# A change to a kernel

A Trainium2 kernel in raw Bass. Each change is traced through the code before it is run; then its result is given, and at the end why.

## The inputs

The reference program's inputs, by name, type and shape:

~~~text
L0_attn_x: float32 [2, 1024, 128]
L0_attn_Wq: float32 [128, 128]
L0_attn_Wk: float32 [128, 128]
L0_attn_Wv: float32 [128, 128]
L0_attn_Wo: float32 [128, 128]
L0_attn_W_down_kv: float32 [128, 32]
L0_attn_W_up_k: float32 [32, 128]
L0_attn_W_up_v: float32 [32, 128]
L0_ffn_router_w: float32 [128, 8]
L0_ffn_w1: float32 [8, 128, 512]
L0_ffn_w2: float32 [8, 512, 128]
L1_attn_attn_norm_w: float32 [128]
L1_attn_Wq: float32 [128, 1024]
L1_attn_Wk: float32 [128, 1024]
L1_attn_Wv: float32 [128, 1024]
L1_attn_Wo: float32 [1024, 128]
L1_attn_attn_out_norm_w: float32 [128]
L1_attn_mlp_norm_w: float32 [128]
L1_attn_Wgate: float32 [128, 512]
L1_attn_Wup: float32 [128, 512]
L1_attn_Wdown: float32 [512, 128]
L1_ffn_router_w: float32 [8, 128]
L1_ffn_wg: float32 [8, 128, 512]
L1_ffn_wu: float32 [8, 128, 512]
L1_ffn_wd: float32 [8, 512, 128]
~~~

## The kernel

This version passes the check below. Parts that the changes do not touch are left out, as marked.

~~~python
from contextlib import ExitStack
import numpy as np
import concourse.bass as bass
from concourse import mybir
ALU = mybir.AluOpType
ACT = mybir.ActivationFunctionType
AX = mybir.AxisListType.X
F32 = mybir.dt.float32
BF16 = mybir.dt.bfloat16
I32 = mybir.dt.int32
P = 128
B, S, D = 2, 1024, 128
T = B * S
NT = T // P
# ... lines 15 to 17 left out
GH = 4
# ... lines 19 to 23 left out
NPART = 3
# ... lines 25 to 32 left out
def load_rows(eng, dram, stack, group, half, side, a, k, loaded):
    at = (a * NPART + k) * HD
    rows = dram["parts"][side, half, (a, k)[side], group, :, :, :]
    eng.dma_start(stack[at:at + HD, half, side, :, :], rows.rearrange("h r t -> r h t")).then_inc(loaded, 16)
LOADS = 2 * NPART * NPART
def host_constants():
# ... lines 39 to 44 left out
    rest = np.where(u > 0, np.exp(2 * c * u.astype(np.float32)), 1.0).astype(np.float32)
    ident = np.eye(P, dtype=np.float32)
    before = (p[:, None] < p[None, :]).astype(np.float32)
    return {
        "c_ramp": np.ascontiguousarray(np.broadcast_to(ramp[None], (P, 2, S))),
        "c_bound": bound, "c_rest": rest, "c_ident": ident, "c_before": before,
# ... lines 51 to 60 stand in the diff
    }
def tools(nc, ctx, last=False):
    stage = nc.next_id()
    taken = []
    def zero():
        numbers = sorted(s.num for s in taken)
        begin = 0
        for n in range(1, len(numbers) + 1):
            if n == len(numbers) or numbers[n] != numbers[n - 1] + 1:
                nc.sync.sem_clear(range(numbers[begin], numbers[n - 1] + 1))
                begin = n
    if not last:
        ctx.callback(zero)
    def sb(name, shape, dt=F32):
        return ctx.enter_context(nc.sbuf_tensor(f"{name}_{stage}", shape, dt))
    def ps(name, shape, dt=F32):
        return ctx.enter_context(nc.psum_tensor(f"{name}_{stage}", shape, dt))
    def sem(name):
        taken.append(ctx.enter_context(nc.semaphore(f"{name}_{stage}")))
        return taken[-1]
# ... lines 81 to 88 left out
    def __init__(self, k, turn=0):
        self.k, self.turn = k, turn
# ... lines 91 to 93 left out
def attention(nc, mem, dram, io):
    with ExitStack() as ctx:
        sb, ps, sem = tools(nc, ctx)
        NU = SB * GH + SB // 2
        HALF = S // 2
        NA = SB * GH * 2
# ... lines 100 to 117 left out
        rest, ident, v_src, o_src = mem["rest"], mem["ident"], mem["v_src"], mem["o_src"]
# ... lines 119 to 125 left out
        spare = stack[2][:, :, :, :, :].rearrange("p a b h t -> p (a b h t)")
# ... lines 127 to 137 left out
        bank = [score[0][:, 0:HALF], score[0][:, HALF:S], score[1][:, 0:HALF], score[1][:, HALF:S],
                out_ps[:, 0:HALF], out_ps[:, HALF:S], row[:, 0, :], row[:, 1, :]]
# ... lines 140 to 149 left out
        stored = [sem(f"stored{b}") for b in range(B)]
        squared, reached, summed, judged, settled = (sem(n) for n in ("squared", "reached", "summed", "judged", "settled"))
# ... lines 152 to 178 left out
        for n, (kind, tile, h) in enumerate(units):
# ... lines 180 to 200 left out
        orders = {(begin, early): merge(begin, early) for begin in (0, EARLY) for early in (0, EARLY)}
# ... lines 202 to 718 left out
def attention_general(nc, mem, dram, io):
    with ExitStack() as ctx:
        sb, ps, sem = tools(nc, ctx)
# ... lines 722 to 725 left out
        top, neg, denom, inv = (sb(n, [P, 1]) for n in ("top", "neg", "denom", "inv"))
        score, turned_ps, out_ps = ps("score", [P, S]), ps("turned", [P, S]), ps("out", [P, HD])
        loaded, tables, set_up, scored, steps, maxed, exped, turned, t_copied, weighted, done = (
            sem(n) for n in ("loaded", "tables", "set_up", "scored", "steps", "maxed", "exped", "turned", "t_copied",
                             "weighted", "done"))
        ident, v_src, o_src = mem["ident"], mem["v_src"], mem["o_src"]
# ... lines 732 to 748 left out
        def _(sp):
            with general(sp):
                sp.dma_start(bound[:, :], io["c_bound"]).then_inc(tables, 16)
                sp.wait_ge(tables, 16)
                with sp.Fori(0, NG) as g:
                  with sp.Fori(0, GH) as h:
                    hold(sp, done, g * (GH * SB) + h * SB + 1)
                    for a in range(NPART):
                        sp.dma_start(queries[a * NPART * HD:(a + 1) * NPART * HD, :],
                                     parts[0, 0, a, g, h, :, :].unsqueeze(0).to_broadcast([NPART, HD, S])).then_inc(loaded, 16)
                        for k in range(NPART):
                            at = (a * NPART + k) * HD
# ... lines 761 to 791 left out
        def _(dve):
            def body(g, h, shift, n):
                base = n * STEPS
                def step(k, ins):
                    ins.then_inc(steps, 1)
                    hold(dve, steps, base + k)
                hold(dve, scored, n + 1)
                dve.tensor_copy(raw[:, :], score[:, :]).then_inc(steps, 1)
                def at(table):
# ... lines 801 to 815 left out
                dve.tensor_scalar(o_heads[:, g, h, (SB - 1) - shift, :], out_ps[:, :], inv[:, 0:1], None, ALU.mult).then_inc(done, 1)
            with general(dve):
# ... lines 818 to 820 left out
                dve.sem_inc(done, 1)
# ... lines 822 to 833 left out
def attention_output(nc, mem, io):
    with ExitStack() as ctx:
        sb, ps, sem = tools(nc, ctx)
# ... lines 837 to 841 left out
        stat_steps = sem("stat_steps")
        ident, o_src, x, y = mem["ident"], mem["o_src"], mem["x_tok"], mem["y"]
        block = ctx.enter_context(nc.Block())
        @block.sync
# ... lines 846 to 859 stand in the diff
            for c in range(NT // 4 + 1):
# ... lines 861 to 896 left out
def layer_norm(nc, mem):
    with ExitStack() as ctx:
        sb, ps, sem = tools(nc, ctx)
        mv = mem["mv"]
        var, std, inv = sb("var", [P, NT]), sb("std", [P, NT]), sb("inv", [P, NT])
        bank = [ps(f"norm_ps{i}", [P, 512]) for i in range(4)]
        steps, var_in, std_in, normed = sem("ln_steps"), sem("var_in"), sem("std_in"), sem("normed")
        turned, copied = sem("ln_turned"), sem("ln_copied")
        x, x_t, y, ident = mem["x_tok"], mem["x_t"], mem["y"], mem["ident"]
        block = ctx.enter_context(nc.Block())
        @block.vector
        def _(dve):
            step = Steps(dve, steps)
            dve.tensor_scalar(var[:, :], mv[:, :, 1], EPS, None, ALU.add).then_inc(var_in, 1)
            dve.wait_ge(std_in, 1)
            step(dve.reciprocal(inv[:, :], std[:, :]))
            for t in range(NT):
                dve.tensor_scalar(x[:, t, :], y[:, t, :], mv[:, t, 0:1], inv[:, t:t + 1],
                                  ALU.subtract, ALU.mult).then_inc(normed, 1)
        @block.scalar
        def _(act):
            act.wait_ge(var_in, 1)
            act.activation(std[:, :], var[:, :], ACT.Sqrt).then_inc(std_in, 1)
# ... lines 920 to 923 left out
        def _(pe):
            for t in range(NT):
                pe.wait_ge(normed, t + 1)
                last = pe.transpose(bank[t // 4][:, t % 4 * P:t % 4 * P + P], x[:, t, :], ident[:, :])
                if t % 4 == 3:
                    last.then_inc(turned, 1)
E = 8
# ... lines 931 to 962 stand in the diff
    names = expert_names(layer)
    up, down, loaded = mem["up_w"], mem["down_w"], mem[f"weights_in{layer}"]
    for j, name in enumerate(names[:-1]):
        sp.dma_start(up[:, j, :, :], io[f"L{layer}_ffn_{name}"].rearrange("e d f -> d e f")).then_inc(loaded, 16)
    sp.dma_start(down[:, :, :], io[f"L{layer}_ffn_{names[-1]}"].rearrange("e (c p) d -> p (e c) d", p=P)).then_inc(loaded, 16)
def mixture(nc, mem, io, layer, weight_name=None, out=None):
    K = 1 + layer
    cap = (C0, C1)[layer]
# ... lines 971 to 990 stand in the diff
            return sb(name, [P, NT, E], dt)
        router = mem["router0"] if layer == 0 else sb("router", [P, 32])
        before, ones, alike = sb("before", [P, P], BF16), sb("ones", [P, P], BF16), sb("alike", [P, P], BF16)
        order, starts = mem["order"], mem["starts"]
        logit_t = sb("logit_t", [P, 512])
        e_x, same, ranked, left = cube("e_x"), cube("same"), cube("ranked"), cube("left")
        pick = [cube(f"pick{k}") for k in range(K)]
        picked_b = cube("picked_b", BF16)
        place, prod = cube("place"), cube("prod")
        kept = cube("kept")
        mx, mx2, denom, inv, prob1, prob2, tie = (sb(n, [P, NT]) for n in ("mx", "mx2", "denom", "inv", "prob1", "prob2", "tie"))
        out_at = [sb(f"out_at{k}", [P, NT]) for k in range(K)]
# ... lines 1003 to 1005 left out
        at_column, at_tile = mem["v_src"][:, :, :, :].rearrange(
# ... lines 1007 to 1015 stand in the diff
        rows_out = sb("rows_out", [P, tiles_e, D])
        weight, weight_t, above = cube("weight"), sb("weight_t", [P, P]), cube("above", BF16)
# ... lines 1018 to 1038 stand in the diff
        folding = weight_folding(sb, sem, xturn_ps, [up_ps[i][0] for i in range(2)]) if layer == 0 else None
        logit_ps, turn_ps = xturn_ps[0], xturn_ps[1][:, :].rearrange("p (j c e) -> p j c e", j=4, c=4)
        place_ps = [up_ps[n][0][:, 0:NT * E].rearrange("p (t e) -> p t e", e=E) for n in range(2)]
        weight_ps, count_ps = down_ps[0][:, 0:P], down_ps[1][:, 0:4]
        bound_ps = down_ps[0][:, P:2 * P].rearrange("p (t e) -> p t e", e=E)
        owner_ps = down_ps[1][:, P:P + 2 * tiles_e].rearrange("p (k t) -> p k t", k=2)
        tables_set, stored = sem("rt_tables"), sem("rt_stored")
# ... lines 1046 to 1056 stand in the diff
            sem(n) for n in ("router_in", "logits_in", "weight_in", "weight_out", "bound_in", "bound_out"))
        above_in = sem("above_in")
        turned = sem("rt_turned")
        x, x_t, ident = mem["x_tok"], mem["x_t"], mem["ident"]
        block = ctx.enter_context(nc.Block())
        logit = turn_ps[:, :, :, 0:E].rearrange("p j c e -> p c j e")
# ... lines 1063 to 1065 left out
        def _(pe):
            pe.wait_ge(mem["route_in"], ROUTE_LOADS)
            pe.wait_ge(mem["router_set"], 1)
            if layer == 1:
                pe.transpose(bound_ps[:, 0, :], mem["router_e"][:, :], ident[0:E, 0:E]).then_inc(turned, 1)
# ... lines 1071 to 1087 left out
            if layer == 1:
                pe.wait_ge(weight_in, 1)
                pe.transpose(weight_ps[:, :], weight[:, :, :], ident[:, :]).then_inc(weight_out, 1)
# ... lines 1091 to 1094 left out
                pe.transpose(bound_ps[:, :, :], bound_t[:, :], ident[:, :]).then_inc(bound_out, 1)
# ... lines 1096 to 1105 left out
            for v in range(NV):
                if v % 8 == 0:
                    pe.wait_ge(columns_in, v // 8 + 1)
# ... lines 1109 to 1157 stand in the diff
                for t in range(NT):
                    c = t // 4
# ... lines 1160 to 1167 left out
        def _(act):
# ... lines 1169 to 1171 left out
            act.activation(e_x[:, :, :], left[:, :, :], ACT.Exp).then_inc(exped, 1)
            act.wait_ge(tiles_in, 1)
            act.activation(visitor[:, :, 1, :], at_tile[:, :, :], ACT.Copy, scale=mem["column"][:, 0:1]).then_inc(visits_in, 1)
            for n in range(E * FC):
                e, c = n // FC, n % FC
# ... lines 1177 to 1183 stand in the diff
                        act.wait_ge(h_in, n - 1)
                    act.activation(acted[:, n % 2, :], up_ps[n % 2][0][:, 0:cap], ACT.Silu).then_inc(acted_in, 1)
# ... lines 1186 to 1197 stand in the diff
            def normalise(n, to, tiles, done):
                for t in tiles:
                    act.activation(to[:, t, :], y[:, t, :], ACT.Identity, bias=shift[:, n, t:t + 1],
                                   scale=inv_n[:, n, t:t + 1]).then_inc(done, 1)
# ... lines 1202 to 1209 stand in the diff
                def copy_turned(c):
                    act.wait_ge(n_turned, c + 1)
                    act.copy(mem["h_t"][:, c * 512:(c + 1) * 512], norm_ps[c % 2][:, :]).then_inc(n_copied, 1)
                for c in range(NT // 4):
                    root(c)
                    act.wait_ge(shift_in, c + 1)
# ... lines 1216 to 1219 left out
        def wide(a):
            return a.unsqueeze(2).to_broadcast([P, NT, E])
# ... lines 1222 to 1224 left out
        def _(dve):
            step = Steps(dve, steps)
            if layer == 1:
                dve.memset(router[:, E:32], 0.0).then_inc(router_in, 1)
                dve.wait_ge(turned, 1)
                dve.tensor_copy(router[:, 0:E], bound_ps[:, 0, :]).then_inc(router_in, 1)
# ... lines 1231 to 1242 left out
            if layer == 1:
# ... lines 1244 to 1250 left out
                step(dve.reciprocal(inv[:, :], denom[:, :]))
                step(dve.tensor_tensor(prob1[:, :], prob1[:, :], inv[:, :], ALU.mult),
                     dve.tensor_tensor(prob2[:, :], prob2[:, :], inv[:, :], ALU.mult))
                step(dve.tensor_tensor(prod[:, :, :], pick[0][:, :, :], wide(prob1[:, :]), ALU.mult),
                     dve.tensor_tensor(left[:, :, :], pick[1][:, :, :], wide(prob2[:, :]), ALU.mult))
# ... lines 1256 to 1261 stand in the diff
                for n in range(BITS // 2):
                    step(dve.tensor_tensor(cand[:, :], found[:, :].to_broadcast([P, 4]), mem["bits"][:, n, :], ALU.bitwise_or))
# ... lines 1264 to 1272 left out
                dve.tensor_copy(bound_t[:, :], found[:, :].bitcast(F32).to_broadcast([P, P])).then_inc(bound_in, 1)
                dve.wait_ge(bound_out, 1)
                dve.tensor_tensor(picked_b[:, :, :], weight[:, :, :], bound_ps[:, :, :], ALU.is_equal).then_inc(cum_in, 1)
                dve.tensor_tensor(above[:, :, :], weight[:, :, :], bound_ps[:, :, :], ALU.is_gt).then_inc(above_in, 1)
# ... lines 1277 to 1279 left out
                step(dve.scalar_tensor_tensor(fit[:, :, :], place_ps[0][:, :, :], float(cap), picked_b[:, :, :], ALU.is_lt, ALU.mult))
                step(dve.tensor_tensor(picked_b[:, :, :], fit[:, :, :], above[:, :, :], ALU.add))
                dve.sem_inc(cum_in, 1)
                step(dve.scalar_tensor_tensor(kept[:, :, :], picked_b[:, :, :], -far, starts[:, 1, :, :], ALU.mult, ALU.add))
                dve.wait_ge(cum_out, 2)
# ... lines 1285 to 1298 stand in the diff
            step(dve.tensor_copy(slot_f[:, :, :], slot[:, 1:3, :]), dve.tensor_copy(slot_b[:, :], slot[:, 1, :]))
            dve.sem_inc(slots_in, 1)
            step(dve.tensor_tensor(at_tile[:, :, :], mem["place"][:, 0:tiles_e].unsqueeze(1).to_broadcast([P, NV, tiles_e]),
                                   slot_f[:, 1, :].unsqueeze(2).to_broadcast([P, NV, tiles_e]), ALU.is_equal))
            dve.sem_inc(tiles_in, 1)
            dve.tensor_tensor(visitor[:, :, 0, :], at_tile[:, :, :], mem["visit"][:, 0:NV, 0:tiles_e], ALU.mult).then_inc(visits_in, 1)
            dve.wait_ge(tables_set, 4)
            for v in range(0, NV, 8):
# ... lines 1307 to 1361 stand in the diff
                if layer == 0:
                    last = dve.tensor_scalar(var[:, 1, of], mem["mv"][:, of, 1], 1.0 + EPS, EPS * EPS, ALU.mult, ALU.add)
                last.then_inc(var_in, 1)
            def shifts(c):
                of = slice(4 * c, 4 * c + 4)
                dve.wait_ge(std_in, c + 1)
                step_y(dve.reciprocal(inv_n[:, :, of], std[:, :, of]))
# ... lines 1369 to 1375 stand in the diff
                spread(c)
            shifts(NT // 4 - 1)
            for t in range(NT - 2, NT):
                if layer == 1:
                    dve.tensor_scalar(x[:, t, :], y[:, t, :], mem["mv"][:, t, 0:1], inv_n[:, 0, t:t + 1],
                                      ALU.subtract, ALU.mult).then_inc(normed, 1)
# ... lines 1382 to 1385 left out
        def _(pool):
            pool.memset(ones[:, :], 1.0).then_inc(tables_set, 1)
            pool.tensor_copy(before[:, :], mem["before_f"][:, :]).then_inc(tables_set, 1)
# ... lines 1389 to 1410 stand in the diff
                        pool.wait_ge(raw_normed, t + 2)
                    else:
                        pool.wait_ge(raw_normed2, 2)
                    pool.tensor_tensor(mem["h_tok"][:, t:t + 2, :], mem["h_tok"][:, t:t + 2, :],
                                       w_row[:, :].unsqueeze(1).to_broadcast([P, 2, D]), ALU.mult).then_inc(weighed, 1)
# ... lines 1416 to 1432 stand in the diff
                    sp.dma_start(out.rearrange("b (t p) d -> p (b t) d", p=P)[:, 4 * c:4 * c + 4, :],
                                 x[:, 4 * c:4 * c + 4, :]).then_inc(out_stored, 16)
                sp.wait_ge(out_stored, 16 * (NT // 4))
# ... lines 1436 to 1438 left out
HC = P // 2
def rms_norm(nc, mem, io, weight):
    with ExitStack() as ctx:
        sb, ps, sem = tools(nc, ctx)
        w_row = sb("w_row", [P, D])
        square, mean, std, inv = (sb(n, [P, NT]) for n in ("square", "mean", "std", "inv"))
        bank = [ps(f"rms_ps{i}", [P, 512]) for i in range(4)]
        loaded, steps, var_in, std_in, normed, turned, copied = (
            sem(n) for n in ("rms_loaded", "rms_steps", "rms_var", "rms_std", "rms_normed", "rms_turned", "rms_copied"))
        y, h_tok, h_t, ident, mv = mem["y"], mem["h_tok"], mem["h_t"], mem["ident"], mem["mv"]
        block = ctx.enter_context(nc.Block())
        @block.sync
        def _(sp):
            sp.dma_start(w_row[:, :], io[weight].rearrange("(a d) -> a d", a=1).to_broadcast([P, D])).then_inc(loaded, 16)
            sp.wait_ge(loaded, 16)
        @block.vector
        def _(dve):
# ... lines 1456 to 1458 left out
            dve.tensor_tensor(mean[:, :], square[:, :], mv[:, :, 1], ALU.add).then_inc(var_in, 1)
            dve.wait_ge(std_in, 1)
# ... lines 1461 to 1528 left out
def linear_attention(nc, mem, io):
    with ExitStack() as ctx:
        sb, ps, sem = tools(nc, ctx)
        sums = [sb(f"sums{i}", [P, D]) for i in range(2)]
# ... lines 1533 to 1538 left out
        mean, std, inv = sb("o_mean", [P, 2, H1]), sb("o_std", [P, 2, H1]), sb("o_inv", [P, 2, H1])
# ... lines 1540 to 1556 left out
        def _(sp):
            sp.dma_start(causal[:, :], io["c_causal"]).then_inc(loaded, 16)
            sp.dma_start(mem["w_gate"][:, :], io["L1_attn_Wgate"]).then_inc(mem["mlp_in"], 16)
# ... lines 1560 to 1566 stand in the diff
            for c in range(NT // 4):
                of = slice(4 * c, 4 * c + 4)
                scale, shift = (mem[n][:, 0, of].unsqueeze(2).to_broadcast([P, 4, D]) for n in ("norm_scale", "norm_shift"))
                pool.tensor_tensor(x[:, of, :], y[:, of, :], scale, ALU.mult).then_inc(x_scaled, 1)
                pool.wait_ge(x_scaled, c + 1)
                pool.tensor_tensor(x[:, of, :], x[:, of, :], shift, ALU.add).then_inc(x_in, 1)
        @block.tensor
        def _(pe):
# ... lines 1575 to 1585 left out
            def attend(n):
                pe.wait_ge(q_copied, 2 * n + 2)
                for part in range(2):
                    at = n * P + part * HC
# ... lines 1590 to 1704 left out
def gated_mlp(nc, mem, io):
    FC = F0 // P
    with ExitStack() as ctx:
        sb, ps, sem = tools(nc, ctx)
        w_gate, w_up, w_down = mem["w_gate"], mem["w_up"], mem["w_down"]
        acted, hidden = sb("acted1", [P, 2, 512]), sb("hidden1", [P, 2, FC, 512])
        up_ps = [[ps(f"gu_ps{i}{j}", [P, 512]) for j in range(2)] for i in range(2)]
        down_ps = [ps(f"dn_ps{i}", [P, 4, D]) for i in range(2)]
        upped, acted_in, h_in, downed, added = (sem(n) for n in ("m_upped", "m_acted", "m_h", "m_downed", "m_added"))
        stat_steps = sem("stat_steps")
# ... lines 1715 to 1719 left out
        def _(pe):
            pe.wait_ge(mem["mlp_in"], 48)
            def down(b):
                pe.wait_ge(h_in, (b + 1) * FC)
                if b >= 2:
                    pe.wait_ge(added, b - 1)
                for k in range(4):
                    for c in range(FC):
                        last = pe.matmul(down_ps[b % 2][:, k, :], hidden[:, b % 2, c, k * P:(k + 1) * P], w_down[:, c, :],
                                         start=(c == 0), stop=(c == FC - 1))
                last.then_inc(downed, 1)
# ... lines 1731 to 1743 left out
        def _(act):
            for n in range(NB * FC):
                act.wait_ge(upped, n + 1)
                if n >= 2:
                    act.wait_ge(h_in, n - 1)
                act.activation(acted[:, n % 2, :], up_ps[n % 2][0][:, :], ACT.Silu).then_inc(acted_in, 1)
        @block.vector
        def _(dve):
            step = Steps(dve, stat_steps)
            dve.tensor_tensor(y[:, :, :], y[:, :, :], x[:, :, :], ALU.add).then_inc(around, 1)
            dve.wait_ge(around, 1)
            for b in range(NB + 1):
                if b < NB:
                    for c in range(FC):
                        n = b * FC + c
                        dve.wait_ge(acted_in, n + 1)
                        if b >= 2:
                            dve.wait_ge(downed, b - 1)
                        dve.tensor_tensor(hidden[:, b % 2, c, :], acted[:, n % 2, :], up_ps[n % 2][1][:, :], ALU.mult).then_inc(h_in, 1)
                if b:
                    dve.wait_ge(downed, b)
                    dve.tensor_tensor(y[:, 4 * b - 4:4 * b, :], y[:, 4 * b - 4:4 * b, :], down_ps[(b - 1) % 2][:, :, :], ALU.add).then_inc(added, 1)
                    dve.wait_ge(added, b)
                    statistics(dve, mem, step, range(4 * b - 4, 4 * b))
def two_layers(nc, io, out):
    with ExitStack() as ctx:
        sb, ps, keep = tools(nc, ctx, last=True)
# ... lines 1771 to 1789 stand in the diff
            sb, ps, sem = tools(nc, layer)
            mem.update(v_src=sb("v_src", [P, NG, SB, 32]), o_src=sb("o_src", [P, NG, SB, 32]), rest=sb("rest", [P, 2 * S - P]))
# ... lines 1792 to 1828 left out
~~~

## The check

Each version is built for the chip and then run in the instruction-level simulator with its race detector on. The run must end, and the outputs must be finite and agree with the reference within bounds. A version can fail by a data race, a semaphore race, a deadlock, NaN or inf, wrong values, a read of memory that it has not written, or a refusal by the build. The simulator fills memory that was never written with NaN and refuses most reads of bytes that still belong to an earlier tile.

## Change 1, to the kernel above

~~~diff
--- before.py
+++ after.py
@@ -51,10 +51,13 @@
         "c_causal": (p[:, None] % HC <= np.arange(HC)[None, :]).astype(np.float32),
         "c_order": np.ascontiguousarray(np.broadcast_to(np.arange(E, 0, -1, dtype=np.float32), (P, E))),
         "c_place": np.ascontiguousarray(np.broadcast_to(np.arange(P, dtype=np.float32), (P, P))),
-        "c_column": np.ascontiguousarray(p[:, None].astype(np.float32)),
-        "c_visit": np.ascontiguousarray(np.broadcast_to(np.arange(1, 2 * NT + 1, dtype=np.float32)[:, None], (P, 2 * NT, MAXT))),
+        "c_column": np.ascontiguousarray(NT * p[:, None].astype(np.float32)),
+        "c_visit": np.ascontiguousarray(np.broadcast_to(
+            np.tile(np.arange(1, NT + 1, dtype=np.float32), 2)[:, None], (P, 2 * NT, MAXT))),
+        "c_spare": (T + np.arange(MAXT)[None, :] * P + p[:, None]).astype(np.float32),
         "c_start": np.ascontiguousarray(np.broadcast_to(
-            np.arange(E, dtype=np.float32)[None, None, :] * np.array([C0, C1], np.float32)[:, None, None], (P, 2, NT, E))),
+            np.arange(E, dtype=np.float32)[None, None, :] * np.array([P * tiles_of(c) for c in (C0, C1)], np.float32)[:, None, None],
+            (P, 2, NT, E))),
         "c_same": (p[:, None] % E == p[None, :] % E).astype(np.float32),
         "c_steps": np.ascontiguousarray(np.broadcast_to(
             (np.arange(4)[None, :] << (BITS - 2 - 2 * np.arange(BITS // 2))[:, None]).astype(np.int32), (P, BITS // 2, 4))),
@@ -846,14 +849,12 @@
         def _(sp):
             sp.dma_start(wo[:, :], io["L0_attn_Wo"]).then_inc(loaded, 16)
             load_route_constants(sp, mem, io)
-            clear_tables(sp, mem, 0)
             load_expert_weights(sp, mem, io, 0)
             sp.wait_ge(loaded, 16)
             sp.wait_ge(mem["route_in"], ROUTE_LOADS)
         @block.gpsimd
         def _(pool):
             pool.memset(mem["router0"][:, E:32], 0.0).then_inc(mem["router_set"], 1)
-            pool.memset(mem["empty"][:, :, :], 0.0).then_inc(mem["empty_set"], 1)
         @block.tensor
         def _(pe):
             pe.wait_ge(loaded, 16)
@@ -931,32 +932,25 @@
 C0 = T // E
 C1 = int(1.25 * T / E)
 F0 = F1 = 512
-MAXT = E * C1 // P
+def tiles_of(cap):
+    return -(-cap // P)
+MAXT = E * tiles_of(C1)
 def route_constants(nc, mem, io, sb, sem):
     mem.update(before_f=sb("before_f", [P, P]), same_f=sb("same_f", [P, P]), order=sb("order", [P, E]),
                starts=sb("starts", [P, 2, NT, E]), place=sb("place", [P, P]), column=sb("column", [P, 1]),
                visit=sb("visit", [P, 2 * NT, MAXT]), bits=sb("bits", [P, BITS // 2, 4], I32),
-               router0=sb("router0", [P, 32]), router_e=sb("router_e", [E, D]),
-               empty=sb("empty", [P, 4, D]))
-    mem["route_in"], mem["empty_set"] = sem("route_in"), sem("empty_set")
-    mem["cleared"] = [sem(f"cleared{i}") for i in range(2)]
+               router0=sb("router0", [P, 32]), router_e=sb("router_e", [E, D]), spare=sb("spare", [P, MAXT]))
+    mem["route_in"] = sem("route_in")
     mem["router_set"] = sem("router_set")
 def load_route_constants(sp, mem, io):
     loaded = mem["route_in"]
     for name, tile in (("c_before", "before_f"), ("c_same", "same_f"), ("c_order", "order"), ("c_starts", "starts"),
-                       ("c_place", "place"), ("c_column", "column"), ("c_visit", "visit"), ("c_steps", "bits"), ("L1_ffn_router_w", "router_e")):
+                       ("c_place", "place"), ("c_column", "column"), ("c_visit", "visit"), ("c_spare", "spare"), ("c_steps", "bits"), ("L1_ffn_router_w", "router_e")):
         source = io["c_start"] if name == "c_starts" else io[name]
         sp.dma_start(mem[tile][:], source).then_inc(loaded, 16)
     sp.dma_start(mem["router0"][:, 0:E], io["L0_ffn_router_w"]).then_inc(loaded, 16)
-ROUTE_LOADS = 10 * 16
-def clear_tables(sp, mem, layer):
-    K = 1 + layer
-    sp.wait_ge(mem["empty_set"], 1)
-    for r in range(0, K * T, 4 * P):
-        sp.dma_start(mem[f"results{layer}"][r:r + 4 * P, :].rearrange("(p k) d -> p k d", k=4),
-                     mem["empty"][:, :, :]).then_inc(mem["cleared"][layer], 16)
-def clears(layer):
-    return 16 * ((1 + layer) * T // (4 * P))
+ROUTE_LOADS = 11 * 16
+AHEAD = 4
 def expert_names(layer):
     return (("w1", "w2"), ("wg", "wu", "wd"))[layer]
 def load_expert_weights(sp, mem, io, layer):
@@ -971,20 +965,10 @@
     far = float(4 * T)
     FC = F0 // P
     ups = len(expert_names(layer)) - 1
-    tiles_e = E * cap // P
-    chunks = tiles_e // 2
+    TE = tiles_of(cap)
+    tiles_e = E * TE
     NV = K * NT
-    WHOLE = 2
-    def turns_at(e):
-        if e < E:
-            begin, end = (-(-n * cap // (2 * P)) for n in (e, e + 1))
-            yield from range(begin, end)
-    def pieces(e):
-        at = e * cap
-        while at < (e + 1) * cap:
-            end = min((at // P + 1) * P, (e + 1) * cap)
-            yield at // P, at % P, at % P + end - at
-            at = end
+    filled = [min(P, cap - j * P) for j in range(TE)]
     with ExitStack() as ctx:
         sb, ps, sem = tools(nc, ctx)
         def cube(name, dt=F32):
@@ -1007,9 +991,7 @@
             "p a b c -> p (a b c)").bitcast(BF16)[:, 0:NV * P].rearrange("p (v c) -> p v c", c=P), sb("at_tile", [P, NV, tiles_e], BF16)
         visitor = sb("visitor", [P, NV, 2, tiles_e], BF16)
         owner, owner_f, vacant = sb("owner", [P, 2, tiles_e], I32), sb("owner_f", [P, tiles_e]), sb("vacant", [P, tiles_e])
-        gate = mem["gate"]
-        rows_in, rows_t = sb("rows_in", [P, tiles_e, D]), sb("rows_t", [P, E * cap])
-        got = [rows_in[:, 0:NT, :], rows_t[:, 0:NT * D].rearrange("p (t d) -> p t d", d=D)][0:K]
+        rows_in, rows_t = sb("rows_in", [P, tiles_e, D + E]), sb("rows_t", [P, E * cap])
         hidden = [tile[:, 0:FC * cap].rearrange("p (c t) -> p c t", c=FC)
                   for tile in (mem["rest"], mem["o_src"][:, :, :, :].rearrange("p a b c -> p (a b c)"))]
         acted = sb("acted", [P, 2, cap])
@@ -1018,21 +1000,21 @@
         found, cand, held = sb("found", [P, 1], I32), sb("cand", [P, 4], I32), sb("held", [P, 4])
         reach, counts = sb("reach", [P, 3, P], BF16), sb("counts", [P, 4], BF16)
         bound_t, fit = sb("bound_t", [P, P]), cube("fit", BF16)
-        got_in = [sem(f"got_in{c}") for c in range(NT // 4)]
-        summed, stat_steps = sem("summed"), sem("stat_steps")
+        sum_in = [sem(f"sum_in{c}") for c in range(NT // 4)]
+        stat_steps, share_in, share_stored, based = sem("stat_steps"), sem("share_in"), sem("share_stored"), sem("based")
         y = mem["y"]
         NN = 2 - layer
         var, std = (sb(n, [P, NN, NT]) for n in ("n_var", "n_std"))
         inv_n, shift = (mem[n][:, 0:NN, :] for n in ("norm_scale", "norm_shift"))
         warm = sb("warm", [P, 1])
-        gates_in, var_in, std_in, shift_in, normed = (sem(n) for n in ("gates_in", "n_var_in", "n_std_in", "n_shift_in", "n_normed"))
+        var_in, std_in, shift_in, normed = (sem(n) for n in ("n_var_in", "n_std_in", "n_shift_in", "n_normed"))
         if layer == 0:
             w_row = sb("w_row", [P, D])
             norm_ps = [ps(f"norm_ps{i}", [P, 512]) for i in range(2)]
             w_in, raw_normed, raw_normed2, weighed, n_turned, n_copied = (
                 sem(n) for n in ("n_w_in", "n_raw", "n_raw2", "n_weighed", "n_turned", "n_copied"))
         else:
-            scaled_in, pre_in, out_stored = sem("scaled_in"), sem("pre_in"), sem("n_stored")
+            out_stored = sem("n_stored")
         xturn_ps = [ps(f"xturn_ps{i}", [P, 512]) for i in range(2)]
         up_ps = [[ps(f"up_ps{i}{j}", [P, 512]) for j in range(ups)] for i in range(2)]
         down_ps = [ps(f"down_ps{i}", [P, 512]) for i in range(2)]
@@ -1046,11 +1028,13 @@
         slots_in, columns_in, tiles_in, visits_in, owners_out, owners_in = (
             sem(n) for n in ("slots_in", "columns_in", "tiles_in", "visits_in", "owners_out", "owners_in"))
         r_in = mem["r_in"]
-        gathered = [16 * (1 + (layer and t < E * C0 // P)) for t in range(tiles_e)]
+        gathered = [16 * (1 + (layer and t < E * tiles_of(C0))) for t in range(tiles_e)]
         xturned, t_copied, upped, h_in, downed, out_in = (sem(n) for n in ("xturned", "t_copied", "upped", "h_in", "downed", "out_in"))
         acted_in = sem("acted_in")
         w_up, w_down, results = mem["up_w"], mem["down_w"], mem[f"results{layer}"]
         rows = mem[f"rows{layer}"]
+        rows_p, results_p = (a.rearrange("(p t) d -> p t d", t=NT) for a in (rows[:, :], results[0:T, :]))
+        share = weight if layer else prod
         routed, steps, exp_in, exped = (sem(n) for n in ("rt_routed", "rt_steps", "rt_exp_in", "rt_exped"))
         cum_in, cum_out, count_in, count_out = (sem(n) for n in ("cum_in", "cum_out", "count_in", "count_out"))
         router_in, logits_in, weight_in, weight_out, bound_in, bound_out = (
@@ -1109,49 +1093,45 @@
                 last = pe.matmul(down_ps[1][:, P:P + 2 * tiles_e], at_column[:, v, :], visitor[:, v, :, :],
                                  start=(v == 0), stop=(v == NV - 1))
             last.then_inc(owners_out, 1)
-            def turn(c):
-                if c >= 2:
-                    pe.wait_ge(t_copied, c - 1)
-                for k in range(2):
-                    pe.wait_ge(r_in[2 * c + k], gathered[2 * c + k])
-                    last = pe.transpose(xturn_ps[c % 2][:, k * P:(k + 1) * P], rows_in[:, 2 * c + k, :], ident[:, :])
-                last.then_inc(xturned, 1)
+            def turn(e, j):
+                if j == 0 and e >= 2:
+                    pe.wait_ge(t_copied, e - 1)
+                tile, n = e * TE + j, filled[j]
+                pe.wait_ge(r_in[tile], gathered[tile])
+                last = pe.transpose(xturn_ps[e % 2][:, j * P:j * P + n], rows_in[0:n, tile, 0:D], ident[0:n, 0:n])
+                if j == TE - 1:
+                    last.then_inc(xturned, 1)
             def up(e, c):
                 n = e * FC + c
                 if c == 0:
-                    pe.wait_ge(t_copied, -(-(e + 1) * cap // (2 * P)))
+                    pe.wait_ge(t_copied, e + 1)
                 if n >= 2:
                     pe.wait_ge(h_in, n - 1)
                 for j in range(ups):
                     last = pe.matmul(up_ps[n % 2][j][:, 0:cap], w_up[:, j, e, c * P:(c + 1) * P],
                                      rows_t[:, e * cap:(e + 1) * cap], start=True, stop=True)
                 last.then_inc(upped, 1)
-            def down(e, k):
-                found = list(pieces(e))
-                if k < len(found):
-                    tile, a, b = found[k]
-                    at = tile * P + a - e * cap
-                    if k == 0:
-                        pe.wait_ge(h_in, (e + 1) * FC)
-                        if e >= 2:
-                            pe.wait_ge(out_in, e - 1)
-                    for c in range(FC):
-                        last = pe.matmul(down_ps[e % 2][a:b, k * P:(k + 1) * P], hidden[e % 2][:, c, at:at + b - a],
-                                         w_down[:, e * FC + c, :], start=(c == 0), stop=(c == FC - 1))
-                    if k == len(found) - 1:
-                        last.then_inc(downed, 1)
-            for c in turns_at(0):
-                turn(c)
+            def down(e, j):
+                if j == 0:
+                    pe.wait_ge(h_in, (e + 1) * FC)
+                    if e >= 2:
+                        pe.wait_ge(out_in, (e - 1) * TE)
+                at, n = j * P, filled[j]
+                for c in range(FC):
+                    last = pe.matmul(down_ps[e % 2][0:n, at:at + P], hidden[e % 2][:, c, at:at + n],
+                                     w_down[:, e * FC + c, :], start=(c == 0), stop=(c == FC - 1))
+                last.then_inc(downed, 1)
+            for j in range(TE):
+                turn(0, j)
             pe.wait_ge(mem[f"weights_in{layer}"], (ups + 1) * 16)
             for e in range(E + 1):
-                ahead = list(turns_at(e + 1))
                 for c in range(FC):
                     if e < E:
                         up(e, c)
-                    if e and c:
+                    if e and 0 < c <= TE:
                         down(e - 1, c - 1)
-                    if c and ahead:
-                        turn(ahead.pop(0))
+                    if e + 1 < E and c < TE:
+                        turn(e + 1, c)
             if folding:
                 fold_weights_products(pe, mem, folding)
             if layer == 0:
@@ -1177,7 +1157,7 @@
                 act.wait_ge(upped, n + 1)
                 if layer == 0:
                     if c == 0 and e >= 2:
-                        act.wait_ge(downed, e - 1)
+                        act.wait_ge(downed, (e - 1) * TE)
                     act.activation(hidden[e % 2][:, c, :], up_ps[n % 2][0][:, 0:cap], ACT.Gelu_apprx_tanh).then_inc(h_in, 1)
                 else:
                     if n >= 2:
@@ -1186,12 +1166,6 @@
             if folding:
                 fold_weights_copies(act, mem, folding)
             act.activation(warm[:, :], mem["column"][:, :], ACT.Sqrt)
-            def scale_second(c):
-                act.wait_ge(gates_in, K)
-                act.wait_ge(got_in[c], K * 16)
-                for t in range(4 * c, 4 * c + 4):
-                    last = act.activation(got[1][:, t, :], got[1][:, t, :], ACT.Copy, scale=gate[:, 1, t:t + 1])
-                last.then_inc(scaled_in, 1)
             def root(c):
                 act.wait_ge(var_in, c + 1)
                 act.activation(std[:, :, 4 * c:4 * c + 4], var[:, :, 4 * c:4 * c + 4], ACT.Sqrt).then_inc(std_in, 1)
@@ -1202,8 +1176,6 @@
             if layer == 1:
                 for c in range(NT // 4):
                     root(c)
-                    if c < WHOLE:
-                        scale_second(WHOLE + c)
                     act.wait_ge(shift_in, c + 1)
                     normalise(0, x, range(4 * c, 4 * c + (4 if c < NT // 4 - 1 else 2)), normed)
             else:
@@ -1256,6 +1228,7 @@
                 step(dve.tensor_tensor(weight[:, :, :], prod[:, :, :], left[:, :, :], ALU.add))
                 step(dve.scalar_tensor_tensor(weight[:, :, :], same[:, :, :], -1.0, weight[:, :, :], ALU.add, ALU.add))
                 dve.sem_inc(weight_in, 1)
+                dve.sem_inc(share_in, 1)
                 step(dve.memset(found[:, :], 0), dve.memset(counts[:, 0:1], float(P)))
                 dve.wait_ge(weight_out, 1)
                 step(dve.tensor_copy(weight_t[:, :], weight_ps[:, :]))
@@ -1285,14 +1258,14 @@
                 step(dve.tensor_tensor(place[:, :, :], kept[:, :, :], place_ps[1][:, :, :], ALU.add))
             else:
                 dve.tensor_copy(picked_b[:, :, :], pick[0][:, :, :]).then_inc(cum_in, 1)
-                step(dve.tensor_tensor(prob1[:, :], mx[:, :], inv[:, :], ALU.mult))
+                dve.tensor_tensor(share[:, :, :], e_x[:, :, :], wide(inv[:, :]), ALU.mult).then_inc(share_in, 1)
                 dve.wait_ge(cum_out, 1)
                 step(dve.tensor_scalar(kept[:, :, :], place_ps[0][:, :, :], float(cap), -far, ALU.is_lt, ALU.mult),
                      dve.tensor_tensor(place[:, :, :], place_ps[0][:, :, :], starts[:, 0, :, :], ALU.add))
                 step(dve.tensor_tensor(place[:, :, :], place[:, :, :], kept[:, :, :], ALU.add))
             for k in range(K):
-                step(dve.tensor_tensor(prod[:, :, :], pick[k][:, :, :], place[:, :, :], ALU.mult))
-                step(dve.tensor_reduce(out_at[k][:, :], prod[:, :, :], AX, ALU.add))
+                step(dve.tensor_tensor(ranked[:, :, :], pick[k][:, :, :], place[:, :, :], ALU.mult))
+                step(dve.tensor_reduce(out_at[k][:, :], ranked[:, :, :], AX, ALU.add))
                 step(dve.tensor_scalar(slot[:, 0, k * NT:(k + 1) * NT], out_at[k][:, :], far, None, ALU.add))
             step(dve.tensor_scalar(slot[:, 1, :], slot[:, 0, :], P - 1, None, ALU.bitwise_and),
                  dve.tensor_scalar(slot[:, 2, :], slot[:, 0, :], 7, None, ALU.arith_shift_right))
@@ -1307,55 +1280,42 @@
                 dve.tensor_tensor(at_column[:, v:v + 8, :], place_b[:, :].unsqueeze(1).to_broadcast([P, 8, P]),
                                   slot_b[:, v:v + 8].unsqueeze(2).to_broadcast([P, 8, P]), ALU.is_equal).then_inc(columns_in, 1)
             dve.wait_ge(owners_out, 1)
-            step(dve.tensor_scalar(vacant[:, :], owner_ps[:, 0, :], 0.0, float(P) + far, ALU.is_equal, ALU.mult),
-                 dve.tensor_scalar(owner_f[:, :], owner_ps[:, 0, :], float(P), -float(P), ALU.mult, ALU.add))
-            step(dve.tensor_tensor(vacant[:, :], vacant[:, :], owner_ps[:, 1, :], ALU.add))
+            step(dve.scalar_tensor_tensor(vacant[:, :], owner_ps[:, 0, :], 0.0, mem["spare"][:, 0:tiles_e], ALU.is_equal, ALU.mult),
+                 dve.tensor_scalar(owner_f[:, :], owner_ps[:, 0, :], 0.0, -1.0, ALU.is_gt, ALU.mult))
+            step(dve.tensor_tensor(vacant[:, :], vacant[:, :], owner_ps[:, 1, :], ALU.add),
+                 dve.tensor_tensor(owner_f[:, :], owner_f[:, :], owner_ps[:, 0, :], ALU.add))
             step(dve.tensor_tensor(owner[:, 0, :], owner_f[:, :], vacant[:, :], ALU.add))
             dve.tensor_scalar(owner[:, 1, :], owner[:, 0, :], T - 1, None, ALU.bitwise_and).then_inc(owners_in, 1)
-            for k in range(K):
-                dve.scalar_tensor_tensor(gate[:, k, :], out_at[k][:, :], 0.0, (prob1, prob2)[k][:, :], ALU.is_lt, ALU.mult
-                                         ).then_inc(gates_in, 1)
-            def turned_rows(c):
-                dve.wait_ge(xturned, c + 1)
-                dve.tensor_copy(rows_t[:, 2 * c * P:(2 * c + 2) * P], xturn_ps[c % 2][:, 0:2 * P]).then_inc(t_copied, 1)
+            def turned_rows(e):
+                dve.wait_ge(xturned, e + 1)
+                dve.tensor_copy(rows_t[:, e * cap:(e + 1) * cap], xturn_ps[e % 2][:, 0:cap]).then_inc(t_copied, 1)
             def gates(e, c):
                 n = e * FC + c
                 dve.wait_ge(acted_in, n + 1)
                 if c == 0 and e >= 2:
-                    dve.wait_ge(downed, e - 1)
+                    dve.wait_ge(downed, (e - 1) * TE)
                 dve.tensor_tensor(hidden[e % 2][:, c, :], acted[:, n % 2, :], up_ps[n % 2][1][:, 0:cap],
                                   ALU.mult).then_inc(h_in, 1)
-            def results_out(e):
-                dve.wait_ge(downed, e + 1)
-                for k, (tile, a, b) in enumerate(pieces(e)):
-                    last = dve.tensor_copy(rows_out[a:b, tile, :], down_ps[e % 2][a:b, k * P:(k + 1) * P])
-                last.then_inc(out_in, 1)
-            for c in turns_at(0):
-                turned_rows(c)
+            def results_out(e, j):
+                tile, n = e * TE + j, filled[j]
+                dve.wait_ge(r_in[tile], gathered[tile])
+                dve.wait_ge(downed, tile + 1)
+                dve.tensor_scalar(rows_out[0:n, tile, :], down_ps[e % 2][0:n, j * P:(j + 1) * P], rows_in[0:n, tile, D + e:D + e + 1],
+                                  None, ALU.mult).then_inc(out_in, 1)
+            turned_rows(0)
             for e in range(E + 1):
-                ahead = list(turns_at(e + 1))
                 for c in range(FC):
                     if e < E and layer == 1:
                         gates(e, c)
-                    if c and ahead:
-                        turned_rows(ahead.pop(0))
+                    if e and 1 < c <= TE:
+                        results_out(e - 1, c - 2)
+                    if e + 1 < E and c == TE - 1:
+                        turned_rows(e + 1)
                 if e:
-                    results_out(e - 1)
+                    results_out(e - 1, TE - 1)
             if folding:
                 scale_output_weights(dve, mem, folding)
             step_y = Steps(dve, stat_steps)
-            def sums(c):
-                dve.wait_ge(got_in[c], K * 16)
-                dve.wait_ge(gates_in, K)
-                of = range(4 * c, 4 * c + 4)
-                if layer == 1 and c >= WHOLE:
-                    dve.wait_ge(pre_in, c - WHOLE + 1)
-                    step_y(*[dve.scalar_tensor_tensor(y[:, t, :], got[0][:, t, :], gate[:, 0, t:t + 1], y[:, t, :],
-                                                      ALU.mult, ALU.add) for t in of])
-                    return
-                for k in range(K):
-                    step_y(*[dve.scalar_tensor_tensor(y[:, t, :], got[k][:, t, :], gate[:, k, t:t + 1],
-                                                      (x, y)[k][:, t, :], ALU.mult, ALU.add) for t in of])
             def spread(c):
                 of = slice(4 * c, 4 * c + 4)
                 last = dve.tensor_scalar(var[:, 0, of], mem["mv"][:, of, 1], EPS, None, ALU.add)
@@ -1369,7 +1329,7 @@
                 dve.scalar_tensor_tensor(shift[:, :, of], mem["mv"][:, of, 0].unsqueeze(1).to_broadcast([P, NN, 4]), -1.0,
                                          inv_n[:, :, of], ALU.mult, ALU.mult).then_inc(shift_in, 1)
             for c in range(NT // 4):
-                sums(c)
+                dve.wait_ge(sum_in[c], 16)
                 if c:
                     shifts(c - 1)
                 statistics(dve, mem, step_y, range(4 * c, 4 * c + 4))
@@ -1389,22 +1349,29 @@
             pool.tensor_copy(alike[:, :], mem["same_f"][:, :]).then_inc(tables_set, 1)
             pool.tensor_copy(place_b[:, :], mem["place"][:, :]).then_inc(tables_set, 1)
             pool.wait_ge(stored, 16 * (NT // 4))
+            pool.wait_ge(share_stored, 16)
             pool.wait_ge(owners_in, 1)
-            for t in range(tiles_e):
-                pool.indirect_dma_start(rows_in[:, t, :], None, rows[:, :],
-                                        bass.IndirectOffsetOnAxis(owner[:, 1, t:t + 1], 0)).then_inc(r_in[t], 16)
-            pool.wait_ge(mem["cleared"][layer], clears(layer))
-            for t in range(tiles_e):
-                pool.wait_ge(out_in, ((t + 1) * P - 1) // cap + 1)
-                pool.indirect_dma_start(results[:, :], bass.IndirectOffsetOnAxis(owner[:, 0, t:t + 1], 0),
-                                        rows_out[:, t, :], None, bounds_check=K * T - 1, oob_is_err=False
-                                        ).then_inc(mem[f"returned{layer}"], 16)
-            if layer == 1:
-                for c in range(WHOLE, NT // 4):
-                    of = slice(4 * c, 4 * c + 4)
-                    pool.wait_ge(scaled_in, c - WHOLE + 1)
-                    pool.tensor_tensor(y[:, of, :], x[:, of, :], got[1][:, of, :], ALU.add).then_inc(pre_in, 1)
-            else:
+            def gathers(e):
+                for j, n in enumerate(filled):
+                    t = e * TE + j
+                    pool.indirect_dma_start(rows_in[0:n, t, :], None, rows[:, :],
+                                            bass.IndirectOffsetOnAxis(owner[0:n, 1, t:t + 1], 0)).then_inc(r_in[t], 16)
+            def sends(e):
+                if layer and e:
+                    pool.wait_ge(mem[f"returned{layer}"], 16 * TE * e)
+                for j, n in enumerate(filled):
+                    t = e * TE + j
+                    pool.wait_ge(out_in, t + 1)
+                    pool.indirect_dma_start(results[:, :], bass.IndirectOffsetOnAxis(owner[0:n, 0, t:t + 1], 0),
+                                            rows_out[0:n, t, :], None, compute_op=ALU.add).then_inc(mem[f"returned{layer}"], 16)
+            for e in range(AHEAD):
+                gathers(e)
+            pool.wait_ge(based, 16 * (NT // 4))
+            for e in range(E):
+                if e + AHEAD < E:
+                    gathers(e + AHEAD)
+                sends(e)
+            if layer == 0:
                 pool.wait_ge(w_in, 16)
                 for t in range(0, NT, 2):
                     if t < NT - 2:
@@ -1416,17 +1383,20 @@
         @block.sync
         def _(sp):
             for c in range(NT // 4):
-                sp.dma_start(rows[4 * c * P:(4 * c + 4) * P, :].rearrange("(t p) d -> p t d", p=P),
-                             x[:, 4 * c:4 * c + 4, :]).then_inc(stored, 16)
+                sp.dma_start(rows_p[:, 4 * c:4 * c + 4, 0:D], x[:, 4 * c:4 * c + 4, :]).then_inc(stored, 16)
+            for c in range(NT // 4):
+                sp.dma_start(results_p[:, 4 * c:4 * c + 4, :], x[:, 4 * c:4 * c + 4, :]).then_inc(based, 16)
+            sp.wait_ge(share_in, 1)
+            sp.dma_start(rows_p[:, :, D:D + E], share[:, :, :]).then_inc(share_stored, 16)
             if layer == 0:
                 sp.dma_start(w_row[:, :], io[weight_name].rearrange("(a d) -> a d", a=1).to_broadcast([P, D])).then_inc(w_in, 16)
                 load_linear_weights(sp, mem, io)
             sp.wait_ge(stored, 16 * (NT // 4))
+            sp.wait_ge(share_stored, 16)
+            sp.wait_ge(based, 16 * (NT // 4))
             sp.wait_ge(mem[f"returned{layer}"], 16 * tiles_e)
             for c in range(NT // 4):
-                for k in range(K):
-                    sent = results[k * T + 4 * c * P:k * T + (4 * c + 4) * P, :]
-                    sp.dma_start(got[k][:, 4 * c:4 * c + 4, :], sent.rearrange("(t p) d -> p t d", p=P)).then_inc(got_in[c], 16)
+                sp.dma_start(y[:, 4 * c:4 * c + 4, :], results_p[:, 4 * c:4 * c + 4, :]).then_inc(sum_in[c], 16)
             if layer == 1:
                 for c in range(NT // 4):
                     sp.wait_ge(normed, 4 * c + 4)
@@ -1560,7 +1530,6 @@
             sp.dma_start(mem["w_up"][:, :], io["L1_attn_Wup"]).then_inc(mem["mlp_in"], 16)
             sp.dma_start(mem["w_down"][:, :, :], io["L1_attn_Wdown"].rearrange("(c p) d -> p c d", p=P)).then_inc(mem["mlp_in"], 16)
             load_expert_weights(sp, mem, io, 1)
-            clear_tables(sp, mem, 1)
             sp.wait_ge(loaded, 16)
         @block.gpsimd
         def _(pool):
@@ -1771,19 +1740,19 @@
         sem = keep
         mem = {
             "x_tok": sb("x_tok", [P, NT, D]), "x_t": sb("x_t", [P, T]), "ident": sb("ident", [P, P]),
-            "y": sb("y", [P, NT, D]), "gate": sb("gate", [P, 2, NT]),
+            "y": sb("y", [P, NT, D]),
             "clamps": sb("clamps", [1, 1], I32),
-            "rows0": nc.dram_tensor("rows0", (T, D), F32, kind="Internal").ap(),
-            "rows1": nc.dram_tensor("rows1", (T, D), F32, kind="Internal").ap(),
-            "results0": nc.dram_tensor("results0", (T, D), F32, kind="Internal").ap(),
-            "results1": nc.dram_tensor("results1", (2 * T, D), F32, kind="Internal").ap(),
+            "rows0": nc.dram_tensor("rows0", (T, D + E), F32, kind="Internal").ap(),
+            "rows1": nc.dram_tensor("rows1", (T, D + E), F32, kind="Internal").ap(),
+            "results0": nc.dram_tensor("results0", (T + E * tiles_of(C0) * P, D), F32, kind="Internal").ap(),
+            "results1": nc.dram_tensor("results1", (T + E * tiles_of(C1) * P, D), F32, kind="Internal").ap(),
         }
         for i in range(2):
             mem[f"returned{i}"] = sem(f"returned{i}")
         dram = {"parts": nc.dram_tensor("parts_dram", (2, 2, NPART, NG, GH, HD, S), BF16, kind="Internal").ap()}
         for i in range(2):
             mem[f"weights_in{i}"] = sem(f"weights_in{i}")
-        mem["r_in"] = [sem(f"r_in{t}") for t in range(E * C1 // P)]
+        mem["r_in"] = [sem(f"r_in{t}") for t in range(MAXT)]
         mem["linear_in"], mem["mlp_in"] = sem("linear_in"), sem("mlp_in")
         mem.update(stats=sb("stats", [P, NT, 6]), mv=sb("mv", [P, NT, 2]))
         with ExitStack() as layer:
~~~

### Trace

1. Hunks in order.
- Host constants: `c_column` becomes 16·p, `c_visit` repeats 1..16, `c_spare` is new, `c_start` steps by P·tiles_of(cap).
- `attention_output` and `linear_attention`: `clear_tables` and the `empty` memset go.
- Route constants: MAXT is 24; `spare` replaces `empty`; `cleared` and `empty_set` go; ROUTE_LOADS is 11·16.
- `mixture` setup: each expert gets TE whole tiles (2, then 3); `rows_in` widens to D+E; semaphores `sum_in`, `share_in`, `share_stored`, `based` are new.
- PE: `turn(e, j)` and `down(e, j)`, with `downed` raised per tile in `down_ps`.
- ACT: the hidden-reuse wait is rescaled and `scale_second` goes.
- DVE: `share`, `ranked` in place of `prod`, owner arithmetic, `results_out(e, j)`; `sums` goes.
- Pool: gathers run ahead by 4; scatters add into `results`.
- SP: stores rows, base and share; reads `y` back from `results`.
- DRAM: `rows` is 136 wide; `results` has T + E·TE·P rows; `r_in` has 24 entries.

2. Do the new indices agree with the new layout? `rows_p` maps (p, t) to row 16p+t. The owner matmul gives t+1 in plane 0 and 16p in plane 1. `owner_f` is t+1−1 = t for an occupied slot, so owner = t+16p. In bf16, 16·127 needs seven significant bits, and 1..16 are exact. A vacant slot gets `spare` = T + tile·128 + p, with `owner_f` = 0. Its maximum is T+16·128−1 in layer 0 and T+24·128−1 in layer 1, inside `results`. `& (T - 1)` keeps the gather inside `rows`. A kept pick's slot is e·128·TE + place, and a dropped one lands past 8192, matching no tile. The indexing is right.

3. Is each share ready before its gather? Layer 0: `dve.tensor_tensor(share[:, :, :], e_x[:, :, :], wide(inv[:, :]), ALU.mult).then_inc(share_in, 1)`. Layer 1 uses `weight`, where `same - 1` is added; a picked entry holds its probability if `same` is the pick mask, whose definition is left out. SP holds `sp.wait_ge(share_in, 1)`, and Pool holds `share_stored`, `stored` and `owners_in` before `gathers`. Moving the later product into `ranked` leaves `prod` intact for the DMA.

4. Gather counts: layer 0 raises `r_in[0..15]` to 16. Layer 1 expects 32 for t < 16 and 16 for 16..23, matching `t < E * tiles_of(C0)`. ROUTE_LOADS counts ten named tables plus the router: 11.

5. Could two additions meet in one `results` row? Layer 0 sends a token once. In layer 1 a token goes to two experts, and `pool.wait_ge(mem[f"returned{layer}"], 16 * TE * e)` holds expert e until every earlier scatter is complete: e=1 at 48, e=4 at 192, e=7 at 336. Spare rows are unique to their slots. The base is held by `pool.wait_ge(based, 16 * (NT // 4))`. The DMA page of the Trainium skill says an accumulate must wait for any earlier access's semaphore; these waits supply that.

6. What do the spare rows hold? `results_p` covers `results[0:T, :]` only, and no printed line but the scatter itself writes rows from T upward. With `compute_op=ALU.add` and no `bounds_check` argument, a vacant slot's scatter reads such a row first. Layer 0 has 2048 slots for 2048 top-1 picks, so any imbalance leaves vacancies. The sum there is NaN, but only rows 0:T are read back, so no output takes it. Whether the simulator objects to that internal read is not settled by printed lines. This stays a risk.

7. Transposes: `turn(0, 0)` writes `xturn_ps[0]` columns 0:128 and `turn(0, 1)` 128:256; layer 1 adds 256:320. `xturned` rises only after the last tile. Expert 2 waits `t_copied` 1 and expert 7 waits 6. Here DVE never reads a bank while PE still fills it.

8. `down` with the bank it fills. PE in iteration e+1 issues `down(e, 0)` at c=1 and `down(e, 1)` at c=2; both target `down_ps[e % 2]`, columns 0:128 and 128:256. Each [P, 512] fp32 tile is 2 KiB, one bank. `last.then_inc(downed, 1)` now closes every tile. DVE, at c=2, runs `dve.wait_ge(downed, tile + 1)` and reads columns 0:128 of that bank. What keeps `down(e, 1)` back until the read ends?

9. PE's waits between the two: `down` with j=1 has none, because both stand under `if j == 0`. `turn(e+2, 1)` waits only `r_in`. `up(e+1, 2)` waits h_in ≥ 4(e+1)+1, raised by ACT in layer 0. In layer 1 DVE raises it through `gates(e+1, 0)`, which DVE issues before `results_out(e, 0)`. Neither path includes `out_in` for tile (e, 0). PE's only `out_in` wait is `(e - 1) * TE` at an expert's first tile, covering reuse two experts later.

10. Trips. For e=0 in layer 0, PE writes `down_ps[0][0:128, 128:256]` while DVE may read `down_ps[0][0:128, 0:128]`. For e=3 the same happens in bank 1. For e=7, iteration 8 issues no `up` and no `turn`: `down(7, 1)` follows `down(7, 0)` at once, just as `downed` 15 releases the DVE read. Partitions are the same quadrants. The PSUM page of the Trainium skill states that a TensorE write and a VectorE read in one bank and quadrant collide even at disjoint columns, and asks for semaphores by bank. The former `down` raised `downed` only after the last piece; that guard is gone.

11. Layer 1 repeats it with three tiles: `down(e, 1)` and `down(e, 2)` run against reads of tiles 0 and 1. Tile 2's read comes after all three and is clear.

12. Remaining waits. Hidden reuse at `(e - 1) * TE` covers expert e−2. PE, DVE and Pool do not form a cycle: gathers for experts 4..7 are issued before sends 0..3. `y` is written by DMA after `returned`, and DVE waits `sum_in[c]` at 16. `x` is rewritten only behind that chain, after `based` completes. SBUF grows by about 4 KiB in layer 1; its total cannot be formed from the printed lines.

13. Weighing: the unordered PE write and DVE read in `down_ps[e % 2]` exist at every expert, and overlap is nearly unavoidable at expert 7. The first pair's read precedes the first scatter, since that scatter waits `out_in` 1, so the pair likely ranks above the never-written spare rows. The expected failure is a PSUM bank conflict.

Verdict before the run: it fails with a data race (chance of passing: 24 in 100).

### Result

The version failed with a data race.

~~~text
PsumBankConflict: PSUM bank conflict (core 0): DVE READ(down_ps0_11803) and the earlier PE WRITE(down_ps0_11803) both use PSUM bank 6, partitions 0-31, and nothing orders them: the earlier instruction is PE instruction #7201 and engine DVE is only synchronized with PE instructions through #7196.
Prior Instruction I-11891 :  PE Matmult out=[dt.float32@down_ps0_11803_set+128:[[512, 128], [1, 128]]] in=[dt.float32@down_w_50_set+384:[[4096, 128], [1, 128]], dt.float32@rest_50_set+896:[[1920, 128], [1, 128]]] start_tensor_calc=False stop_tensor_calc=True tile_size=(128, 128) tile_position=(0, 0)  update:S[downed_11803]++1
Current Instruction I-12369 : DVE TensorScalarPtr wait:S[downed_11803]>=1 out=[dt.float32@rows_out_11803_set:[[2048, 128], [1, 128]]] in=[dt.float32@down_ps0_11803_set:[[512, 128], [1, 128]], dt.float32@rows_in_11803_set+128:[[2176, 128], [1, 1]]] op0=AluOpType.mult reverse0=False op1=AluOpType.bypass reverse1=False apply_transpose=False is_tensor_scalar_addr=False is_scalar_tensor_tensor=False is_tensor_tensor_scan=False negate_second_output=False  update:S[out_in_11803]++1
~~~

## Trying a fix

Steps 8 to 10 found it: `down_ps0_11803`, bank 6, PE #7201 writing columns from 128, DVE released by `downed` >= 1 and synchronized only through #7196. The read must wait for all TE tiles of its expert; `results_out` serves both layers, so one line suffices.

~~~diff
--- before.py
+++ after.py
@@ -1300,5 +1300,5 @@
                 tile, n = e * TE + j, filled[j]
                 dve.wait_ge(r_in[tile], gathered[tile])
-                dve.wait_ge(downed, tile + 1)
+                dve.wait_ge(downed, (e + 1) * TE)
                 dve.tensor_scalar(rows_out[0:n, tile, :], down_ps[e % 2][0:n, j * P:(j + 1) * P], rows_in[0:n, tile, D + e:D + e + 1],
                                   None, ALU.mult).then_inc(out_in, 1)
~~~

Every DVE read now follows its expert's last `down`, and the next write to that bank already waits `out_in`. No cycle arises: in layer 1 `down(e - 1, 2)` follows `up(e, 3)`, which needs only `gates(e, 1)`, issued before the first `results_out(e - 1, 0)`. The counts end at 16 and 24. The hidden risk is the adding scatter into never-written spare rows of `results`, first reached now; it keeps the chance moderate. Chance of passing: 66 in 100.

The patched version passed the check.

The run confirms that the bank conflict is gone and that the scatters, any into the spare rows included, pass the check; the patched version was not run on a chip. The patch cures the fault. It gives up reading one tile while PE fills the expert's next. The "must" of the try is too strong: PE's next `down` into the bank could wait for the read instead. `downed` still rises per tile, but every printed wait on it is now a multiple of TE.

## Why change 1 failed

The deciding rule comes from the message and the PSUM page of the Trainium skill: bank and quadrant count, not columns. Before the change, `downed` rose only after an expert's last piece, which protected the same per-expert banks.

A chip is harmed where the two accesses overlap: the page reports a collision error and mostly wrong data for the reader, disjoint columns included. Not run on a chip.

The trace in hindsight. Steps 8 to 10 decided it, and they hold: step 10's first trip, e=0 in layer 0, is the pair that the message prints.

"nearly unavoidable at expert 7" in step 13 is a guess about timing; the checker needed only the missing order. Step 3 rests on left-out lines for `same`, and step 12's SBUF total could not be formed; the build did accept the kernel.

What step 6 doubted, scatter-adds into rows from T upward that no other printed line writes, is also in the patched version, which leaves it alone; the check accepts it. What those rows hold on a chip is not shown; only rows 0:T are read back.

To carry over. When a semaphore that closed a whole group in one PSUM bank and quadrant is changed to rise per tile, check that the reader waits for the group's last write or that the PE's next write to that bank and quadrant waits for the reader, even where the columns are disjoint.
